# A change to a kernel

A Trainium2 kernel in raw Bass. Each change is traced through the code before it is run; then its result is given, and at the end why.

## The inputs

From the reference program:

~~~python
kernel_name = 'mk_gnn_ffn_d4_gnn_r32_e10b88'
~~~

The reference program's inputs, by name, type and shape:

~~~text
x: float32 [3125, 256]
src: int32 [53125]
dst: int32 [53125]
edge_attr_8: float32 [53125, 8]
edge_weight: float32 [53125]
L0_gnn_W: float32 [4, 256, 64]
L0_gnn_a_src: float32 [4, 64, 1]
L0_gnn_a_dst: float32 [4, 64, 1]
L0_ffn_router_w: float32 [8, 256]
L0_ffn_w1: float32 [8, 256, 256]
L0_ffn_b1: float32 [8, 256]
L0_ffn_w2: float32 [8, 256, 256]
L0_ffn_b2: float32 [8, 256]
L1_gnn_W_rel: float32 [256, 256]
L1_gnn_b_rel: float32 [256]
L1_gnn_W_root: float32 [256, 256]
L1_gnn_gamma: float32 [256]
L1_gnn_beta: float32 [256]
L1_ffn_W1: float32 [256, 1024]
L1_ffn_b1: float32 [1024]
L1_ffn_Wg: float32 [1024, 8]
L1_ffn_bg: float32 [8]
L1_ffn_Wd: float32 [8, 1024, 256]
L1_ffn_bd: float32 [8, 256]
L2_gnn_W1: float32 [256, 256]
L2_gnn_as1: float32 [256]
L2_gnn_ad1: float32 [256]
L2_gnn_b1: float32 [256]
L2_gnn_W2: float32 [256, 256]
L2_gnn_as2: float32 [256]
L2_gnn_ad2: float32 [256]
L2_gnn_b2: float32 [256]
L2_gnn_W3: float32 [256, 256]
L2_gnn_as3: float32 [256]
L2_gnn_ad3: float32 [256]
L2_gnn_b3: float32 [256]
L2_ffn_Wr: float32 [256, 8]
L2_ffn_br: float32 [8]
L2_ffn_ln_g: float32 [8, 256]
L2_ffn_ln_b: float32 [8, 256]
L2_ffn_W1: float32 [8, 256, 1024]
L2_ffn_b1: float32 [8, 1024]
L2_ffn_W2: float32 [8, 1024, 256]
L2_ffn_b2: float32 [8, 256]
L3_gnn_c1_w1: float32 [256, 256]
L3_gnn_c1_b1: float32 [256]
L3_gnn_c1_w2: float32 [256, 256]
L3_gnn_c1_b2: float32 [256]
L3_gnn_c1_g: float32 [256]
L3_gnn_c1_b: float32 [256]
L3_gnn_bn1_g: float32 [256]
L3_gnn_bn1_b: float32 [256]
L3_gnn_c2_w1: float32 [256, 256]
L3_gnn_c2_b1: float32 [256]
L3_gnn_c2_w2: float32 [256, 256]
L3_gnn_c2_b2: float32 [256]
L3_gnn_c2_g: float32 [256]
L3_gnn_c2_b: float32 [256]
L3_gnn_bn2_g: float32 [256]
L3_gnn_bn2_b: float32 [256]
L3_ffn_Wr: float32 [256, 8]
L3_ffn_br: float32 [8]
L3_ffn_W1: float32 [8, 256, 512]
L3_ffn_b1: float32 [8, 512]
L3_ffn_W2: float32 [8, 512, 256]
L3_ffn_b2: float32 [8, 256]
L3_ffn_gamma: float32 [256]
L3_ffn_beta: float32 [256]
~~~

## The kernel

This version passes the check below. Parts that the changes do not touch are left out, as marked.

~~~python
from contextlib import ExitStack
import concourse.bass as bass
from concourse import mybir
F32 = mybir.dt.float32
BF16 = mybir.dt.bfloat16
I32 = mybir.dt.int32
I16 = mybir.dt.int16
U16 = mybir.dt.uint16
ALU = mybir.AluOpType
ACT = mybir.ActivationFunctionType
AX_X = mybir.AxisListType.X
RMAX = bass.bass_isa.ReduceOp.max
N, E, C = 3125, 53125, 256
P = 125
T = N // P
CH = E // P
# ... lines 17 to 23 left out
R_CH = CH // T
ROUNDS = CH // R_CH
WIN = 160
# ... lines 27 to 39 left out
    count = 0
# ... lines 41 to 54 left out
    def sb(self, name, shape, dt=F32):
        return self.stack.enter_context(self.nc.sbuf_tensor(self.tag + name, shape, dt))
    def psum(self, name, shape, dt=F32):
        return self.stack.enter_context(self.nc.psum_tensor(self.tag + name, shape, dt))
    def sem(self, name):
        self.sems.append(self.nc.alloc_semaphore(self.tag + name))
        return self.sems[-1]
# ... lines 62 to 64 left out
    def __init__(self, eng, sem, base=0):
        self.eng, self.sem, self.base, self.n = eng, sem, base, 0
# ... lines 67 to 70 left out
def tile(t):
    return bass.ds(t, 1)
# ... lines 73 to 76 left out
class Graph:
    def __init__(self, nc, stack):
        def sb(name, shape, dt=F32):
            return stack.enter_context(nc.sbuf_tensor(name, shape, dt))
# ... lines 81 to 87 left out
        self.ones = sb("ones", [128, P])
        self.range = sb("chunk_range", [P, 2, 3, 32], I32)
        self.windows = sb("windows", [P, 3, 32], I32)
        self.tiles = sb("group_tiles", [P, 3, 32], I32)
# ... lines 92 to 95 left out
        before = eng.value_load(own[:, 2, tile(j)], min_val=0, max_val=most * T)
        return rounds, before
    def chunks_of(self, eng, j, spans=True):
        first = eng.value_load(self.range[0:1, int(spans), 0, tile(j)], min_val=0, max_val=CH - 1)
        return first, *self.rounds_of(eng, j, spans)
    def tiles_of(self, eng, r):
        first = eng.value_load(self.tiles[0:1, 0, tile(r)], min_val=0, max_val=T - 1)
        count = eng.value_load(self.tiles[0:1, 1, tile(r)], min_val=1, max_val=T)
        before = eng.value_load(self.tiles[0:1, 2, tile(r)], min_val=0, max_val=T * ROUNDS)
        return first, count, before
    def windows_of(self, eng, r):
        most = -(-N // WIN)
        first = eng.value_load(self.windows[0:1, 0, tile(r)], min_val=0, max_val=N - 1)
        count = eng.value_load(self.windows[0:1, 1, tile(r)], min_val=1, max_val=most)
        before = eng.value_load(self.windows[0:1, 2, tile(r)], min_val=0, max_val=most * ROUNDS)
        return first, count, before
def window_at(nc, first, w):
    at = nc.s_assert_within(first + w * WIN, 0, N - 1, skip_runtime_bounds_check_because="a round's last window starts at or before its last destination")
    return bass.ds(at, WIN)
def tile_at(nc, first, q):
    return nc.s_assert_within(first + q, 0, T - 1, skip_runtime_bounds_check_because="the tiles of a group end at its last tile")
def visit_after(nc, g, eng, r, q, count):
    r = nc.s_assert_within(r + (q + 1) // count, 0, ROUNDS, skip_runtime_bounds_check_because="the visits of a group end with it")
    first = eng.value_load(g.tiles[0:1, 0, tile(r)], min_val=0, max_val=T - 1)
    return r, tile_at(nc, first, (q + 1) % count)
def turn_of(nc, v):
    return bass.ds(nc.s_assert_within(v % 2, 0, 1, skip_runtime_bounds_check_because="a remainder by two"), 1)
def chunk_at(nc, first, i, u=U):
    return nc.s_assert_within(first + i * u, 0, CH - 1, skip_runtime_bounds_check_because="the rounds of a tile start at or before its last chunk")
def load_graph(nc, g, src, dst, weight, x, X):
    with Phase(nc) as ph:
# ... lines 127 to 131 left out
        ends = ph.sb("ends", [P, 2, CH])
# ... lines 133 to 162 left out
        def _(pool):
# ... lines 164 to 171 left out
            pool.partition_all_reduce(ends_all[:], ends[:], P, RMAX).then_inc(joined, 1)
# ... lines 173 to 181 left out
        def _(dve):
# ... lines 183 to 194 left out
            dve.sem_inc(ends_ready, 1)
# ... lines 196 to 205 left out
            dve.sem_inc(reached, 1)
# ... lines 207 to 268 left out
    then(dve.scalar_tensor_tensor(out=var[:], in0=diff[:], scalar=0.25, in1=var[:], op0=ALU.mult, op1=ALU.add))
# ... lines 270 to 274 left out
def normalize(nc, g, X, XT, XN=None, unit_rows=False, twice=False, table=None):
    with Phase(nc) as ph:
# ... lines 277 to 340 left out
        def _(act):
            act.sem_inc(slot_kept, GT)
            act.sem_inc(kept, GT)
# ... lines 344 to 348 left out
            with act.Fori(0, NG) as i:
                for k in range(GT):
                    if XN is not None:
                        act.wait_ge(slot_ready, i * GT + k + 1)
                        act.activation(XN[:, tile(i * GT + k), :].rearrange("p a c -> p (a c)"), slot[:, k], ACT.Copy,
                                       scale=inv[:, tile(i * GT + k)] if twice else 1.0).then_inc(slot_kept, 1)
# ... lines 355 to 358 left out
        def _(pe):
            pe.sem_inc(slot_turned, GT)
# ... lines 361 to 368 left out
def project(nc, g, XT, weight, out, bias=None, relu=False, table=None, fold=(), att=None):
# ... lines 370 to 372 left out
    with Phase(nc) as ph:
# ... lines 374 to 389 left out
        def _(sp):
            sp.dma_start(w[:, :, 0:width], weight.rearrange("(h p) n -> p h n", p=128)).then_inc(loaded, 16)
            if bias is not None:
                sp.dma_start(b_row[:], bias).then_inc(loaded, 16)
            for n, (_, v) in enumerate(fold):
                sp.dma_start(vec[:, n], v.partition_broadcast(128)).then_inc(loaded, 16)
            if table:
                with sp.Fori(0, NG) as i:
                    sp.wait_ge(kept, (i + 2) * GT)
                    for dram, lo, n in table:
                        sp.dma_start(dram[bass.ds(i * GN, GN), :].rearrange("(t p) c -> p t c", p=P),
                                     out[:, bass.ds(i * GT, GT), lo:lo + n]).then_inc(stored, 16)
                sp.wait_ge(stored, 16 * NG * len(table))
        @block.vector
        def _(dve):
            dve.wait_ge(loaded, 16 * n_loads)
            then = Steps(dve, folded)
            at = width
# ... lines 408 to 420 left out
        def _(pe):
            pe.sem_inc(multiplied, GT)
# ... lines 423 to 436 left out
        def _(act):
            act.sem_inc(kept, GT)
            with act.Fori(0, NG) as i:
                for k in range(GT):
                    act.wait_ge(multiplied, (i + 1) * GT + k + 1)
                    act.activation(out[:, tile(i * GT + k), :].rearrange("p a c -> p (a c)"), acc[:, k, 0:full],
                                   ACT.Relu if relu else ACT.Copy).then_inc(kept, 1)
def supply_indices(nc, g, eng, index, index_ready, free, copy):
    def span(j):
        first, rounds, before = g.chunks_of(eng, j)
        with eng.Fori(0, rounds) as i:
            c = chunk_at(nc, first, i)
            for k in range(U):
                eng.wait_ge(free[k], before + i)
                copy(index[:, k:k + 1], g.src[:, bass.ds(c + k, 1)]).then_inc(index_ready, 1)
    with eng.Fori(0, SPANS_N) as j:
        span(j)
def gather_messages(g, pool, table, message, message_ready, index, index_ready):
    total = pool.value_load(g.range[0:1, 1, 2, SPANS_N:SPANS_N + 1], min_val=SPANS_N, max_val=-(-CH // U) * SPANS_N)
    with pool.Fori(0, total) as i:
        for k in range(U):
            pool.wait_ge(index_ready, i * U + k + 1)
# ... lines 459 to 461 left out
def aggregate(nc, g, table, AT):
    with Phase(nc) as ph:
# ... lines 464 to 467 left out
        index_ready = ph.sem("index_ready")
        message_ready = [ph.sem(f"message_ready{k}") for k in range(R_CH)]
        spread_ready = ph.sem("spread_ready")
        used = [ph.sem(f"used{k}") for k in range(R_CH)]
# ... lines 472 to 474 left out
        def _(act):
            with act.Fori(0, ROUNDS) as r:
                before = g.windows_of(act, r)[2]
                for k in range(R_CH):
                    act.wait_ge(used[k], before)
                    act.copy(index[:, k:k + 1], g.src[:, bass.ds(r * R_CH + k, 1)]).then_inc(index_ready, 1)
        @block.gpsimd
        def _(pool):
            with pool.Fori(0, ROUNDS) as r:
                for k in range(R_CH):
                    pool.wait_ge(index_ready, r * R_CH + k + 1)
# ... lines 486 to 489 left out
        def _(dve):
            dve.memset(AT[:], 0.0).then_inc(added, 1)
            with dve.Fori(0, ROUNDS) as r:
                first, count, before = g.windows_of(dve, r)
                with dve.Fori(0, count) as w:
                    window = window_at(nc, first, w)
                    for k in range(R_CH):
                        dve.wait_ge(used[k], before + w)
                        dve.tensor_scalar(spread[:, k], g.iota[:, window], g.dstf[:, bass.ds(r * R_CH + k, 1)],
                                          g.weight[:, bass.ds(r * R_CH + k, 1)], ALU.is_equal, ALU.mult).then_inc(spread_ready, 1)
                    dve.wait_ge(used[R_CH - 1], before + w + 1)
# ... lines 501 to 504 left out
        def _(pe):
            with pe.Fori(0, ROUNDS) as r:
                first, count, before = g.windows_of(pe, r)
                with pe.Fori(0, count) as w:
                    pe.wait_ge(added, before + w + 1)
                    for k in range(R_CH):
                        pe.wait_ge(spread_ready, (before + w) * R_CH + k + 1)
                        pe.wait_ge(message_ready[k], r * 16 + 16)
                        for h in range(KH):
                            last = pe.matmul(acc[:, h, 0:WIN], message[:, k, h * 128:(h + 1) * 128], spread[:, k],
                                             start=(k == 0), stop=(k == R_CH - 1))
                        last.then_inc(used[k], 1)
def finite(g, lo, hi):
    return g.iota[:, lo:hi].bitcast(BF16)
def count_edges(nc, g, counts, expert_rows):
    with Phase(nc) as ph:
        srcf = ph.sb("srcf", [P, CH + PAD])
        from_ = ph.sb("from", [P, UC, N], BF16)
        to = ph.sb("to", [P, UC, P], BF16)
        zero16 = ph.sb("zero16", [P, P], BF16)
# ... lines 525 to 528 left out
        setup = ph.sem("setup")
# ... lines 530 to 538 left out
        def _(dve):
            dve.tensor_copy(srcf[:], g.src[:]).then_inc(setup, 1)
            dve.tensor_copy(ident16[:], g.ident[0:P, 0:P]).then_inc(setup, 1)
            dve.memset(zero16[:], 0.0).then_inc(setup, 1)
            dve.memset(has_loop[:, 0:LOOPED], 1.0).then_inc(setup, 1)
            dve.memset(has_loop[:, LOOPED:T], 0.0).then_inc(setup, 1)
            dve.wait_ge(setup, 5)
            with dve.Fori(0, T) as j:
                first, rounds, before = g.chunks_of(dve, j, spans=False)
                with dve.Fori(0, rounds) as i:
                    c = chunk_at(nc, first, i, UC)
                    for k in range(UC):
                        dve.wait_ge(used[k], before + i)
                        dve.tensor_scalar(to[:, k], g.iota[:, nodes(j)], g.dstf[:, bass.ds(c + k, 1)], None,
                                          ALU.is_equal).then_inc(ready, 1)
                        dve.tensor_scalar(from_[:, k], g.iota[:, 0:N], srcf[:, bass.ds(c + k, 1)], None,
                                          ALU.is_equal).then_inc(ready, 1)
# ... lines 556 to 559 left out
        def _(pe):
            pe.wait_ge(setup, 5)
            with pe.Fori(0, T) as j:
                rounds, before = g.rounds_of(pe, j, spans=False)
                pe.wait_ge(tile_kept, j)
                for b, (lo, hi) in enumerate(SPANS):
                    pe.matmul(acc[:, b, 0:hi - lo], zero16[:], finite(g, lo, hi), start=True, stop=False)
                pe.nop(nofuse=True)
                with pe.Fori(0, rounds) as i:
                    for k in range(UC):
                        pe.wait_ge(ready, (before + i) * (2 * UC) + 2 * k + 2)
                        for b, (lo, hi) in enumerate(SPANS):
                            last = pe.matmul(acc[:, b, 0:hi - lo], to[:, k], from_[:, k, lo:hi], start=False, stop=False)
                        last.then_inc(used[k], 1)
                for b, (lo, hi) in enumerate(SPANS):
                    last = pe.matmul(acc[:, b, 0:hi - lo], zero16[:], finite(g, lo, hi), start=False, stop=True)
                last.then_inc(tile_done, 1)
        @block.scalar
        def _(act):
            with act.Fori(0, T) as j:
                act.wait_ge(tile_done, j + 1)
                act.wait_ge(stored, j * 16)
                for b, (lo, hi) in enumerate(SPANS):
                    last = act.activation(total[:, lo:hi], acc[:, b, 0:hi - lo], ACT.Copy)
# ... lines 584 to 595 left out
PARTS_OF = 3
PIECES = ((0, 5), (5, 4), (9, 4), (13, 4))
def attend_edges(nc, g, table, a_dst, dst_flat, dst_row, X):
    W = C + HEADS
    GE = R_CH * P
    AW = PARTS_OF * HEADS
    NP = len(PIECES)
    with Phase(nc) as ph:
        own = ph.sb("own", [P, CH], I32)
        own16 = ph.sb("own16", [P, CH], I16)
# ... lines 606 to 611 stand in the diff
        index = ph.sb("index", [P, 2, R_CH], I32)
        message = ph.sb("message", [P, 2, R_CH, W])
        dst_all = ph.sb("dst_all", [128, 2, GE], I16)
        from_dst = ph.sb("from_dst", [P, 2, GE], BF16)
        spread = ph.sb("spread", [P, R_CH, P])
        logit = ph.sb("logit", [P, R_CH, HEADS])
# ... lines 618 to 630 left out
        row_made = ph.sem("row_made")
        row_stored = ph.sem("row_stored")
        counted = ph.sem("counted")
        setup = ph.sem("setup")
        step = ph.sem("step")
# ... lines 636 to 641 stand in the diff
        term_ready = ph.sem("term_ready")
        term_used = ph.sem("term_used")
        part_ready = ph.sem("part_ready")
        turned = ph.sem("turned")
# ... lines 646 to 648 left out
        raised = ph.sem("raised")
        scaled = ph.sem("scaled")
        spread_ready = ph.sem("spread_ready")
        spread_used = ph.sem("spread_used")
# ... lines 653 to 659 stand in the diff
        STEPS = 5
        def over_groups(eng, one):
            with eng.Fori(0, ROUNDS // 2) as i:
                for m in range(2):
                    one(i * 2 + m, i, m)
# ... lines 665 to 679 stand in the diff
            sp.wait_ge(row_made, 2)
            sp.dma_start(dst_row[0:E].rearrange("(p c) -> p c", p=P), own16[:]).then_inc(row_stored, 16)
            sp.dma_start(dst_row[E:E + GE].rearrange("(p c) -> p c", p=P), blank[:]).then_inc(row_stored, 16)
            sp.wait_ge(row_stored, 32)
            def one(r, i, m):
                sp.wait_ge(ends_done, r + 1)
                sp.dma_start(dst_all[:, m], dst_row[bass.ds(r * GE, GE)].partition_broadcast(128)).then_inc(dst_loaded[m], 16)
            over_groups(sp, one)
            for m in range(2):
                one(ROUNDS - 1 + m, ROUNDS // 2, m)
        @block.scalar
# ... lines 691 to 696 stand in the diff
                act.activation(message[:, m, :, C:W], logit[:], ACT.Exp, bias=minus[:, 0:1]).then_inc(raised, 1)
                with act.Fori(0, count) as q:
                    act.wait_ge(change_ready, before + q + 1)
# ... lines 700 to 711 stand in the diff
            act.activation(peak_of[:], peak_of[:], ACT.Exp, bias=minus[:, 0:1]).then_inc(last_done, 1)
# ... lines 713 to 719 stand in the diff
            dve.sem_inc(visit_added, 3)
            dve.sem_inc(factor_ready, 1)
            dve.memset(blank[:], 0).then_inc(row_made, 1)
            dve.wait_ge(own_loaded, 16)
# ... lines 724 to 729 stand in the diff
                then(dve.tensor_copy(a_part[:, :, n], value[:]))
                if n < PARTS_OF - 1:
                    then(dve.tensor_tensor(rest[:], value[:], a_part[:, :, n], ALU.subtract))
# ... lines 733 to 762 stand in the diff
                dve.wait_ge(term_used, r + 3)
                dve.wait_ge(landed[m], (i + 1) * (16 * R_CH))
                then(dve.tensor_tensor(logit[:], logit[:], message[:, m, :, C:W], ALU.add))
                then(dve.scalar_tensor_tensor(out=logit[:], in0=logit[:], scalar=0.2, in1=logit[:], op0=ALU.mult, op1=ALU.max))
                then(dve.tensor_tensor(logit[:], logit[:], g.weight[:, bass.ds(r * R_CH, R_CH)].unsqueeze(2).to_broadcast([P, R_CH, HEADS]), ALU.mult))
                dve.tensor_reduce(part_max[:], logit[:].rearrange("p k h -> p (k h)"), AX_X, ALU.max).then_inc(part_ready, 1)
                dve.wait_ge(turned, r + 1)
                then(dve.tensor_reduce(top[:, 1:2], small[0:1, 0:P], AX_X, ALU.max))
                dve.tensor_tensor(top[:, 0:1], top[:, 0:1], top[:, 1:2], ALU.max).then_inc(top_ready, 1)
                dve.wait_ge(peak_ready, r + 1)
                dve.tensor_scalar(minus[:], small[:, 256:257], -1.0, None, ALU.mult).then_inc(logit_ready, 1)
                then(dve.tensor_copy(peak[:], small[:, 256:257]))
                dve.wait_ge(raised, r + 1)
                for lo, n in PIECES:
# ... lines 777 to 782 stand in the diff
                    dve.wait_ge(factor_ready, v + 1)
                    dve.tensor_scalar(change[:], peak_of[:, tile(t)], peak[:, 0:1], None, ALU.subtract).then_inc(change_ready, 1)
                    after, t_after = visit_after(nc, g, dve, r, q, count)
                    spreads(after, t_after, v + 1)
                    dve.wait_ge(change_ready, v + 1)
                    dve.wait_ge(factor_ready, v + 2)
                    dve.wait_ge(spread_used, v * NP + 2 * NP)
                    dve.tensor_tensor(peak_of[:, tile(t)], peak_of[:, tile(t)], peak[:, 0:1], ALU.max).then_inc(visit_added, 1)
                    o = total[:, tile(t), :].rearrange("p a c -> p (a c)")
                    dve.scalar_tensor_tensor(out=o, in0=o, scalar=factor[:, 0:1], in1=acc[:, turn_of(nc, v), 0:W].rearrange("p a c -> p (a c)"),
# ... lines 793 to 805 stand in the diff
            f = peak_of[:].unsqueeze(2).to_broadcast([P, T, HEADS])
            then(dve.tensor_tensor(den[:], total[:, :, C:W], f, ALU.mult))
            then(dve.tensor_scalar(den[:], den[:], 1e-10, None, ALU.add))
            then(dve.reciprocal(den[:], den[:]))
            then(dve.tensor_tensor(den[:], den[:], f, ALU.mult))
            o = total[:, :, 0:C].rearrange("p t (h o) -> p t h o", h=HEADS)
            then(dve.tensor_tensor(o, o, den[:].unsqueeze(3).to_broadcast([P, T, HEADS, HO]), ALU.mult))
# ... lines 813 to 824 stand in the diff
                    one_of = from_dst[:, turn_of(nc, before + q)].rearrange("p a e -> p (a e)")
                    for k in range(R_CH):
                        last = pe.matmul(at[:, k * AW:(k + 1) * AW], one_of[:, k * P:(k + 1) * P],
                                         a_part[:, tile(t)].rearrange("p a n h -> p (a n h)"), start=False, stop=False)
                    last.then_inc(from_used, 1)
                pe.matmul(at, zero16[:, 0:P], zero16[:], start=False, stop=True).then_inc(term_ready, 1)
            def one(r, i, m, more=True):
                if more:
                    terms(r + 1, 1 - m)
                first, count, before = g.tiles_of(pe, r)
                pe.wait_ge(part_ready, r + 1)
                pe.transpose(small[0:1, 0:P], part_max[:], g.ident[0:P, 0:P]).then_inc(turned, 1)
                pe.wait_ge(top_ready, r + 1)
                pe.matmul(small[:, 256:257], g.ones[0:1, 0:P], top[:, 0:1], start=True, stop=True).then_inc(peak_ready, 1)
                with pe.Fori(0, count) as q:
                    v = before + q
                    at = acc[:, turn_of(nc, v), 0:W].rearrange("p a c -> p (a c)")
                    pe.wait_ge(visit_added, v * 2 + 1)
                    for s, (lo, n) in enumerate(PIECES):
                        pe.wait_ge(spread_ready, v * NP + s + 1)
                        pe.wait_ge(scaled, r * NP + s + 1)
                        for k in range(lo, lo + n):
                            last = pe.matmul(at, spread[:, k], message[:, m, k], start=(k == 0), stop=(k == R_CH - 1))
                        last.then_inc(spread_used, 1)
            terms(0, 0)
            over_groups(pe, one)
            one(ROUNDS - 1, ROUNDS // 2, 0, more=False)
# ... lines 852 to 859 left out
def first_largest(dve, then, values, order, pick, key, peak, n_rows):
    full = [values.shape[0], n_rows, values.shape[-1]]
    then(dve.tensor_reduce(peak, values, AX_X, ALU.max))
    then(dve.tensor_tensor(pick, values, peak.unsqueeze(2).to_broadcast(full), ALU.is_equal))
    then(dve.tensor_tensor(pick, pick, order, ALU.mult))
    then(dve.tensor_reduce(key, pick, AX_X, ALU.max))
    then(dve.tensor_tensor(pick, order, key.unsqueeze(2).to_broadcast(full), ALU.is_equal))
# ... lines 867 to 908 left out
def place(nc, g, picks, slot, plan):
    K = len(picks)
    MORE = N // UN
    with Phase(nc) as ph:
# ... lines 913 to 936 left out
        def _(pe):
# ... lines 938 to 940 left out
            pe.matmul(acc[:, 1, 0:T * NX], g.ones[0:P, :], both[:].rearrange("p t e -> p (t e)"), start=True, stop=True).then_inc(counted, 1)
        @block.vector
        def _(dve):
# ... lines 944 to 948 left out
            dve.sem_inc(picked, 1)
# ... lines 950 to 980 left out
def deal_rows(nc, XN, slot, K, dealt):
    with Phase(nc) as ph:
        index = ph.sb("index", [P, GT, K], I32)
        sent = ph.sb("sent", [P, GT, C])
        index_ready = ph.sem("index_ready")
# ... lines 986 to 989 left out
        def _(dve):
            with dve.Fori(0, NG) as i:
                for t in range(GT):
                    dve.wait_ge(stored[t], i * (16 * K))
                    dve.tensor_copy(index[:, t], slot[:, tile(i * GT + t), 0:K].rearrange("p a k -> p (a k)")).then_inc(index_ready, 1)
# ... lines 995 to 1001 left out
        def _(pool):
            with pool.Fori(0, NG) as i:
                for t in range(GT):
                    pool.wait_ge(index_ready, i * GT + t + 1)
# ... lines 1006 to 1012 left out
def collect_rows(nc, made, slot, weight, K, X, keep=None):
    R = GT * K
    BLOCKS = [(k, first, count) for k in range(K) for first, count in PARTS]
    with Phase(nc) as ph:
        index = ph.sb("index", [P, K, GT], I32)
        got = ph.sb("got", [P, R, C])
        index_ready = ph.sem("index_ready")
# ... lines 1020 to 1024 left out
        def _(act):
            with act.Fori(0, NG) as i:
                for k, first, count in BLOCKS:
                    act.wait_ge(used, i * R + k * GT + first + count)
                    act.copy(index[:, k, first:first + count],
                             slot[:, bass.ds(i * GT + first, count), k:k + 1].rearrange("p t a -> p (t a)")).then_inc(index_ready, 1)
        @block.gpsimd
        def _(pool):
            with pool.Fori(0, NG) as i:
                for n, (k, first, count) in enumerate(BLOCKS):
                    pool.wait_ge(index_ready, i * len(BLOCKS) + n + 1)
# ... lines 1036 to 1040 left out
        def _(dve):
            dve.sem_inc(used, R)
# ... lines 1043 to 1054 left out
def experts_on_units(nc, g, dealt, made, plan, w1, b1, w2, b2, hidden, gain=None, offset=None):
    HC = hidden // 128
    one_up = w1.shape[0] == 1
    with Phase(nc) as ph:
# ... lines 1059 to 1151 left out
        def _(act):
            act.dma_start(rows_in[:], unit_rows(dealt, 0)).then_inc(rows_loaded, 16)
            def expert(e, s, q, units, before):
                act.wait_ge(loaded[s], (q + 1) * 16 * n_loads)
                act.nop(nofuse=True)
                with act.Fori(0, units) as i:
# ... lines 1158 to 1162 left out
                    for h in range(KH):
                        if gain is not None:
                            act.activation(xT[:, h], turned[:, h * UN:(h + 1) * UN], ACT.Identity, bias=offset_s[:, s, h:h + 1],
                                           scale=gain_s[:, s, h:h + 1]).then_inc(xT_ready, 1)
# ... lines 1167 to 1169 left out
                    for c in range(HC):
                        act.wait_ge(up_done, v * HC + c + 1)
                        act.activation(hid[:, c], up[:, c % 4, 0:UN], ACT.Gelu, bias=b1s[:, s, c:c + 1]).then_inc(hid_ready, 1)
            over_experts(act, expert)
        @block.vector
        def _(dve):
            def expert(e, s, q, units, before):
# ... lines 1177 to 1186 left out
                dve.sem_inc(slot_free[s], 1)
# ... lines 1188 to 1201 left out
def experts(nc, g, XT, share, out, w1, b1, w2, hidden, gain=None, offset=None, pairs=4, choose=None):
    HC = hidden // 128
    with Phase(nc) as ph:
# ... lines 1205 to 1272 left out
        def _(act):
            with act.Fori(0, pairs) as q:
                for s in range(2):
# ... lines 1276 to 1279 left out
                    with act.Fori(0, NG) as i:
# ... lines 1281 to 1283 left out
                        for first, count in PARTS:
                            for c in range(HC):
                                act.wait_ge(up_done, unit * UP + n + 1)
                                act.activation(hid[:, c, first * P:(first + count) * P], up[:, n % 3, 0:count * P], ACT.Gelu,
                                               bias=b1s[:, s, c:c + 1]).then_inc(hid_ready, 1)
                                n += 1
        @block.vector
        def _(dve):
            with dve.Fori(0, pairs) as q:
                for s in range(2):
# ... lines 1294 to 1310 left out
                    dve.sem_inc(slot_free[s], 1)
def dense_features(nc, g, inputs, bias, out):
    M = len(inputs)
    with Phase(nc) as ph:
# ... lines 1315 to 1322 left out
        def _(sp):
            for m, (weight, _) in enumerate(inputs):
                sp.dma_start(w[:, m], weight.rearrange("(h p) n -> p h n", p=128)).then_inc(loaded, 16)
            sp.dma_start(b[:], bias).then_inc(loaded, 16)
# ... lines 1327 to 1340 left out
        def _(act):
            act.sem_inc(kept, 4)
            act.wait_ge(loaded, 16 * (M + 1))
            with act.Fori(0, NG) as i:
                for n in range(4):
                    o, (first, count) = n // 2, PARTS[n % 2]
                    act.wait_ge(multiplied, i * 4 + n + 1)
                    act.activation(out[:, o, nodes(i * GT + first, count)], acc[:, n, 0:count * P], ACT.Identity,
                                   bias=b[:, o:o + 1]).then_inc(kept, 1)
def norm_over_nodes(nc, g, F, gamma, beta, relu, add=None):
    with Phase(nc) as ph:
# ... lines 1352 to 1357 left out
        scale = ph.sb("scale", [128, KH])
# ... lines 1359 to 1397 left out
        def _(act):
# ... lines 1399 to 1405 left out
            for h in range(KH):
                act.activation(F[:, h], F[:, h], ACT.Relu if relu else ACT.Identity, bias=shift[:, h:h + 1],
                               scale=scale[:, h:h + 1]).then_inc(normed, 1)
# ... lines 1409 to 1440 left out
def hidden_logits(nc, g, XT, w1, b1, wg, bg, logits):
    hidden = w1.shape[-1]
    HC = hidden // 128
    with Phase(nc) as ph:
# ... lines 1445 to 1493 left out
        def _(act):
            act.wait_ge(loaded, 64)
            with act.Fori(0, NG) as i:
                for m, (first, count) in enumerate(PARTS):
                    act.wait_ge(gate_done, i * 2)
                    for c in range(HC):
                        act.wait_ge(up_done, i * UP + m * HC + c + 1)
                        act.activation(hid[:, m, c, 0:count * P], up[:, c % 4, 0:count * P], ACT.Gelu,
                                       bias=b1s[:, c:c + 1]).then_inc(hid_ready, 1)
# ... lines 1503 to 1514 left out
def attend_nodes(nc, g, counts, XT, weight, a_src, a_dst, bias, out):
    W = 6
    with Phase(nc) as ph:
# ... lines 1518 to 1531 left out
        count = ph.sb("count", [P, 3, N], U16)
# ... lines 1533 to 1568 left out
        def over_tiles(eng, one, begin=0):
# ... lines 1570 to 1574 left out
        def _(sp):
# ... lines 1576 to 1578 left out
            sp.dma_start(b_all[:], bias.partition_broadcast(P)).then_inc(loaded, 16)
            def one(t, i, k):
                sp.wait_ge(count_free, t + 1)
                sp.dma_start(count[:, k % 3], counts[nodes(t), :]).then_inc(count_ready[k % 3], 16)
            over_tiles(sp, one)
        @block.vector
        def _(dve):
            dve.sem_inc(count_free, 3)
            dve.sem_inc(acc_free, 2)
# ... lines 1588 to 1606 left out
            def mask(t, i, k, before=None):
                s = k % 2
                dve.wait_ge(count_ready[k % 3], (i * 2 + k // 3 + 1) * 16)
                dve.tensor_scalar(pen[:], count[:, k % 3], 0.0, -BIG, ALU.is_equal, ALU.mult).then_inc(pen_made, 1)
# ... lines 1611 to 1625 left out
            def one(t, i, k, begins=True, masks=True, ends=True):
                s = k % 2
                if begins:
                    leaky(t, k)
                if masks:
                    mask(t + 1, i, k + 1, before=t)
                dve.wait_ge(raised, t + 1)
                dve.tensor_tensor_reduce(out=e[:, s], in0=e[:, s], in1=count[:, k % 3], scale=1.0, scalar=0.0, op0=ALU.mult,
                                         op1=ALU.add, accum_out=den[:, s:s + 1]).then_inc(weighed, 1)
                dve.wait_ge(weighed, t + 1)
                dve.tensor_scalar(den[:, s:s + 1], den[:, s:s + 1], 1e-16, None, ALU.add).then_inc(count_free, 1)
                dve.wait_ge(count_free, t + 4)
                dve.reciprocal(den[:, s:s + 1], den[:, s:s + 1]).then_inc(den_ready, 1)
                if ends:
                    end(t - 1, k - 1, through=t)
# ... lines 1641 to 1662 left out
        def _(act):
            def spread_low(t, k):
                act.wait_ge(masked, t + 1)
                act.wait_ge(leaky_ready, t)
                act.activation(e_low[:], e[:, k % 2], ACT.Identity, bias=low[:, tile(t)], scale=0.2).then_inc(e_low_ready, 1)
            def exponents(t, k):
# ... lines 1669 to 1671 left out
                act.activation(e[:, s], e[:, s], ACT.Exp, bias=minus[:, s:s + 1]).then_inc(raised, 1)
# ... lines 1673 to 1679 left out
            def one(t, k, coming=2):
                keep(t, 0, 4)
                if coming > 0:
                    exponents(t + 1, k + 1)
                keep(t, 4, RUNS - 1)
                if coming > 1:
                    spread_low(t + 2, k + 2)
                keep(t, RUNS - 1, RUNS)
            for b, (lo, hi) in enumerate(SPANS):
                act.wait_ge(s_done, b + 1)
                act.activation(S[:, lo:hi], banks[b % GT][:, 0:hi - lo], ACT.Copy).then_inc(s_kept, 1)
            act.wait_ge(s_kept, len(SPANS))
            act.sem_inc(h_kept, GT)
# ... lines 1693 to 1711 left out
        def _(pe):
            pe.sem_inc(projected, GT)
# ... lines 1714 to 1728 left out
            def one(t, i, k):
                s = k % 2
                pe.wait_ge(weighed, t + 1)
                for r in range(RUNS):
                    pe.wait_ge(run_kept, t * RUNS + max(r - 3, 0))
                    for a in range(4 * r, min(4 * r + 4, T)):
                        last = pe.transpose(turned[:, r % 4, (a % 4) * P:(a % 4 + 1) * P], e[:, s, a * P:(a + 1) * P], g.ident[0:P, 0:P])
                    last.then_inc(run_turned, 1)
                pe.wait_ge(acc_free, t + 1)
                for r in range(RUNS):
                    pe.wait_ge(run_kept, t * RUNS + r + 1)
                    for a in range(4 * r, min(4 * r + 4, T)):
                        last = pe.matmul(acc[:, s, 0:C], eT[:, r % 4, a % 4], H[:, a, 0:C], start=(a == 0), stop=(a == T - 1))
                    last.then_inc(run_used, 1)
            over_tiles(pe, one)
def gelu_rows(nc, g, R, XT=None, X=None):
    with Phase(nc) as ph:
# ... lines 1746 to 1757 left out
        if XT is not None:
            @block.tensor
            def _(pe):
                pe.sem_inc(slot_turned, GT)
# ... lines 1762 to 1769 left out
            def _(dve):
                dve.sem_inc(kept, GT)
# ... lines 1772 to 1776 left out
        else:
            @block.vector
            def _(dve):
                dve.sem_inc(slot_turned, GT)
# ... lines 1781 to 1786 left out
def route_whole(nc, g, XT, weight, bias, number, share):
    with Phase(nc) as ph:
# ... lines 1789 to 1816 left out
        def _(sp):
            sp.dma_start(w[:], weight.rearrange("(h p) n -> p h n", p=128)).then_inc(loaded, 16)
            sp.dma_start(b[:, 0], bias).then_inc(loaded, 16)
# ... lines 1820 to 1823 left out
        def _(pe):
# ... lines 1825 to 1830 left out
            pe.matmul(acc[:, 64:66], g.ones[0:1, :], top2[:, 0], start=True, stop=True).then_inc(multiplied, 1)
# ... lines 1832 to 1837 left out
        def _(dve):
# ... lines 1839 to 1864 left out
            dve.sem_inc(top_ready, 1)
            dve.wait_ge(multiplied, 2)
            then(dve.tensor_copy(share[:], acc[:, 64:66].unsqueeze(1).to_broadcast([P, T, 2])))
def route_biases(nc, g, number, share, bias, out):
    with Phase(nc) as ph:
# ... lines 1870 to 1874 left out
        def _(sp):
            for n in range(2):
                e = sp.value_load(number[0:1, n:n + 1], min_val=0, max_val=NX - 1)
                sp.dma_start(b[:, n], bias[bass.ds(e, 1), :].rearrange("a c -> (a c)").partition_broadcast(P)).then_inc(loaded, 16)
# ... lines 1879 to 1885 left out
def add_layer_norm(nc, g, R, gamma, beta, X, result):
    with Phase(nc) as ph:
# ... lines 1888 to 1921 left out
        def _(act):
# ... lines 1923 to 1925 left out
            with act.Fori(0, NG) as i:
                for k in range(GT):
                    t = i * GT + k
                    o = R[:, tile(t), :].rearrange("p a c -> p (a c)")
                    act.activation(o, o, ACT.Identity, bias=minus[:, tile(t)], scale=rstd[:, tile(t)]).then_inc(normed, 1)
        @block.vector
        def _(dve):
# ... lines 1933 to 1941 left out
            dve.sem_inc(scales_ready, 1)
# ... lines 1943 to 2000 left out
def build(nc, arrays, begin=0, end=8):
    d = {name: nc.dram_tensor("in_" + name, a.shape, mybir.dt.from_np(a.dtype), kind="ExternalInput").ap()
         for name, a in arrays.items()}
    result = nc.dram_tensor("out", (N, C), F32, kind="ExternalOutput").ap()
    table = nc.dram_tensor("node_table", (N, C), F32, kind="Internal").ap()
    edge_table = nc.dram_tensor("edge_table", (N, C + HEADS), F32, kind="Internal").ap()
    dst_row = nc.dram_tensor("dst_row", (E + R_CH * P,), I16, kind="Internal").ap()
    scratch = tuple(nc.dram_tensor(name, ((UNITS_MOST + 1) * UN, C), F32, kind="Internal").ap() for name in ("dealt", "made"))
    counts = nc.dram_tensor("edge_counts", (N, N), U16, kind="Internal").ap()
    with ExitStack() as top:
        X = top.enter_context(nc.sbuf_tensor("X", [P, T, C], F32))
        XT = top.enter_context(nc.sbuf_tensor("XT", [128, KH, N], F32))
        g = Graph(nc, top)
        load_graph(nc, g, d["src"], d["dst"], d["edge_weight"], d["x"], X)
        if begin <= 0 < end:
            normalize(nc, g, X, XT)
            with ExitStack() as st:
# ... lines 2018 to 2022 left out
                attend_edges(nc, g, edge_table, a_dst, d["dst_flat"], dst_row, X)
# ... lines 2024 to 2060 left out
        if begin <= 5 < end:
            with ExitStack() as st:
# ... lines 2063 to 2065 left out
                project(nc, g, XT, d["L2_ffn_Wr"], logits, bias=d["L2_ffn_br"])
                sparse_experts(nc, g, logits, XN, X, scratch, K=2, hidden=4 * C, w1=d["L2_ffn_W1"], b1=d["L2_ffn_b1"],
                               w2=d["L2_ffn_W2"], b2=d["L2_ffn_b2"], gain=d["L2_ffn_ln_g"], offset=d["L2_ffn_ln_b"])
        if begin <= 6 < end:
            with ExitStack() as st:
# ... lines 2071 to 2073 left out
                for n in "12":
                    c = "L3_gnn_c" + n
                    with ExitStack() as s2:
                        H = s2.enter_context(nc.sbuf_tensor("H3" + n, [P, T, C], F32))
                        project(nc, g, XT if n == "1" else F, d[c + "_w1"], H, bias=d[c + "_b1"], relu=True, table=((table, 0, C),))
# ... lines 2079 to 2083 left out
        if begin <= 7 < end:
            with ExitStack() as st:
# ... lines 2086 to 2091 left out
                experts(nc, g, XT, share, XN, d["L3_ffn_W1"], d["L3_ffn_b1"], d["L3_ffn_W2"], 2 * C, pairs=1,
                        choose=lambda eng, s: eng.value_load(number[0:1, s:s + 1], min_val=0, max_val=NX - 1))
# ... lines 2094 to 2102 left out
~~~

## The check

Each version is built for the chip and then run in the instruction-level simulator with its race detector on. The run must end, and the outputs must be finite and agree with the reference within bounds. A version can fail by a data race, a semaphore race, a deadlock, NaN or inf, wrong values, a read of memory that it has not written, or a refusal by the build. The simulator fills memory that was never written with NaN and refuses most reads of bytes that still belong to an earlier tile. The race detector takes semaphore waits and drains, with what follows from them, as order. Queue order serves between TensorE's matmuls and transposes, except in the row-tile case below; on another engine it does not order a compute instruction's write after an earlier compute instruction's read, whatever the distance. It also counts as data races, when nothing orders them, two engines on one PSUM bank and 32-partition quadrant, reads included; two matmuls from different row tiles of one tiling mode into one bank and quadrant; and two Pool instructions in which different Q7 cores both read or both write the same 16 partitions, the cores being counted from each operand's start partition. A wait on an engine's compute instruction covers its earlier compute instructions. Most reads of SBUF or PSUM bytes last written under another tensor's name are refused, padding included.

## Change 1, to the kernel above

~~~diff
--- before.py
+++ after.py
@@ -606,6 +606,7 @@
         blank = ph.sb("blank", [P, R_CH], I16)
         node_i = ph.sb("node_i", [P, T], I32)
         node = ph.sb("node", [P, T])
+        far = ph.sb("far", [P, GE], BF16)
         rest = ph.sb("rest", [P, T, HEADS])
         a_part = ph.sb("a_part", [P, T, PARTS_OF, HEADS], BF16)
         zero16 = ph.sb("zero16", [P, R_CH * AW], BF16)
@@ -636,6 +637,7 @@
         index_ready = ph.sem("index_ready")
         landed = [ph.sem(f"landed{m}") for m in range(2)]
         dst_loaded = [ph.sem(f"dst_loaded{m}") for m in range(2)]
+        far_ready = ph.sem("far_ready")
         from_ready = ph.sem("from_ready")
         from_used = ph.sem("from_used")
         ends_done = ph.sem("ends_done")
@@ -653,7 +655,6 @@
         change_ready = ph.sem("change_ready")
         factor_ready = ph.sem("factor_ready")
         visit_added = ph.sem("visit_added")
-        group_done = ph.sem("group_done")
         last_ready = ph.sem("last_ready")
         last_done = ph.sem("last_done")
         block = ph.block()
@@ -665,15 +666,25 @@
         @block.gpsimd
         def _(pool):
             pool.iota(node_i[:], pattern=[[P, T]], base=0, channel_multiplier=1).then_inc(counted, 1)
-            def one(r, i, m):
-                pool.wait_ge(index_ready, r + 1)
-                pool.wait_ge(group_done, r + 1)
-                pool.nop(nofuse=True)
-                for k in range(R_CH):
+            def rows_of(r, m, lo, n):
+                for k in range(lo, lo + n):
                     pool.indirect_dma_start(message[:, m, k, :], None, table,
                                             bass.IndirectOffsetOnAxis(ap=index[:, m, k:k + 1], axis=0)).then_inc(landed[m], 16)
-            over_groups(pool, one)
-            one(ROUNDS - 1, ROUNDS // 2, 0)
+            def one(r, m):
+                pool.wait_ge(index_ready, r + 1)
+                ended = pool.value_load(g.tiles[0:1, 2, tile(r - 1)], min_val=1, max_val=T * ROUNDS)
+                for s, (lo, n) in enumerate(PIECES):
+                    pool.wait_ge(spread_used, ended * NP + s + 1)
+                    pool.nop(nofuse=True)
+                    rows_of(r, m, lo, n)
+            for m in range(2):
+                pool.wait_ge(index_ready, m + 1)
+                pool.nop(nofuse=True)
+                rows_of(m, m, 0, R_CH)
+            with pool.Fori(1, ROUNDS // 2) as i:
+                for m in range(2):
+                    one(i * 2 + m, m)
+            one(ROUNDS - 1, 0)
         @block.sync
         def _(sp):
             sp.dma_start(own[:], dst_flat).then_inc(own_loaded, 16)
@@ -691,6 +702,19 @@
         def _(act):
             def indices(r, m):
                 act.copy(index[:, m], g.src[:, bass.ds(r * R_CH, R_CH)]).then_inc(index_ready, 1)
+            def ends(r, t, v):
+                act.wait_ge(from_used, v + 1)
+                act.activation(far[:], dst_all[0:P, turn_of(nc, r)].rearrange("p a e -> p (a e)"), ACT.Abs, bias=node[:, tile(t)]).then_inc(far_ready, 1)
+                act.wait_ge(far_ready, v + 1)
+                act.activation(from_dst[:, turn_of(nc, v)].rearrange("p a e -> p (a e)"), far[:], ACT.Relu, scale=-1.0,
+                               bias=g.ones[0:P, 0:1]).then_inc(from_ready, 1)
+                act.wait_ge(from_ready, v + 1)
+            def ends_of(r, m, i):
+                first, count, before = g.tiles_of(act, r)
+                act.wait_ge(dst_loaded[m], i * 16 + 16)
+                with act.Fori(0, count) as q:
+                    ends(r, tile_at(nc, first, q), before + q)
+                act.sem_inc(ends_done, 1)
             def exponents(r, m):
                 _, count, before = g.tiles_of(act, r)
                 act.wait_ge(logit_ready, r + 1)
@@ -700,12 +724,15 @@
                     act.wait_ge(visit_added, (before + q) * 2 + 3)
                     act.activation(factor[:], change[:], ACT.Exp).then_inc(factor_ready, 1)
             def one(r, i, m):
+                ends_of(r + 1, 1 - m, i + m)
                 act.wait_ge(landed[m], (i + 1) * (16 * R_CH))
                 act.nop(nofuse=True)
                 indices(r + 2, m)
                 exponents(r, m)
             for m in range(2):
                 indices(m, m)
+            act.wait_ge(setup, 2)
+            ends_of(0, 0, 0)
             over_groups(act, one)
             exponents(ROUNDS - 1, 0)
             act.wait_ge(last_ready, 1)
@@ -713,7 +740,7 @@
         @block.vector
         def _(dve):
             then = Steps(dve, setup)
-            dve.sem_inc(from_used, 1)
+            dve.sem_inc(from_used, 2)
             dve.sem_inc(spread_used, NP)
             dve.sem_inc(ends_done, 2)
             dve.sem_inc(term_used, 2)
@@ -724,6 +751,7 @@
             dve.tensor_copy(own16[:], own[:]).then_inc(row_made, 1)
             dve.wait_ge(counted, 1)
             then(dve.tensor_copy(node[:], node_i[:]))
+            then(dve.tensor_scalar(node[:], node[:], -1.0, None, ALU.mult))
             then(dve.memset(zero16[:], 0.0))
             for n in range(PARTS_OF):
                 value = a_dst if n == 0 else rest
@@ -733,30 +761,14 @@
             then(dve.memset(total[:], 0.0))
             then(dve.memset(peak_of[:], -BIG))
             then(dve.memset(top[:], -BIG))
-            def ends(r, t, v):
-                dve.tensor_scalar(from_dst[:, turn_of(nc, v)].rearrange("p a e -> p (a e)"),
-                                  dst_all[0:P, turn_of(nc, r)].rearrange("p a e -> p (a e)"), node[:, tile(t)], None, ALU.is_equal).then_inc(from_ready, 1)
-            def ends_after(r):
-                _, count, before = g.tiles_of(dve, r)
-                with dve.Fori(0, count) as q:
-                    dve.wait_ge(from_used, before + q + 1)
-                    after, t = visit_after(nc, g, dve, r, q, count)
-                    ends(after, t, before + q + 1)
-                dve.wait_ge(from_ready, before + count + 1)
-                dve.sem_inc(ends_done, 1)
             def spreads(r, t, v):
                 for s, (lo, n) in enumerate(PIECES):
                     dve.wait_ge(spread_used, v * NP + s + 1)
                     dve.tensor_tensor(spread[:, lo:lo + n], g.iota[:, nodes(t)].unsqueeze(1).to_broadcast([P, n, P]),
                                       g.dstf[:, bass.ds(r * R_CH + lo, n)].unsqueeze(2).to_broadcast([P, n, P]),
                                       ALU.is_equal).then_inc(spread_ready, 1)
-            def one(r, i, m, more=True):
+            def one(r, i, m):
                 then = Steps(dve, step, r * STEPS)
-                if more:
-                    dve.wait_ge(dst_loaded[1 - m], (i + m + 1) * 16)
-                    dve.wait_ge(dst_loaded[m], (i + 2) * 16)
-                    ends_after(r + 1)
-                first, count, before = g.tiles_of(dve, r)
                 dve.wait_ge(term_ready, r + 1)
                 dve.tensor_reduce(logit[:], term[:, m, 0:R_CH * AW].rearrange("p (k n h) -> p k h n", k=R_CH, n=PARTS_OF),
                                   AX_X, ALU.add).then_inc(term_used, 1)
@@ -777,6 +789,7 @@
                     rows_of = message[:, m, lo:lo + n]
                     o = rows_of[:, :, 0:C].rearrange("p k (h o) -> p k h o", h=HEADS)
                     dve.tensor_tensor(o, o, rows_of[:, :, C:W].unsqueeze(3).to_broadcast([P, n, HEADS, HO]), ALU.mult).then_inc(scaled, 1)
+                first, count, before = g.tiles_of(dve, r)
                 with dve.Fori(0, count) as q:
                     t = tile_at(nc, first, q)
                     v = before + q
@@ -793,13 +806,9 @@
                                              op0=ALU.mult, op1=ALU.add).then_inc(visit_added, 1)
                     dve.wait_ge(visit_added, v * 2 + 5)
             first, count, before = g.tiles_of(dve, 0)
-            dve.wait_ge(dst_loaded[0], 16)
-            dve.wait_ge(dst_loaded[1], 16)
-            ends(0, first, 0)
-            ends_after(0)
             spreads(0, first, 0)
             over_groups(dve, one)
-            one(ROUNDS - 1, ROUNDS // 2, 0, more=False)
+            one(ROUNDS - 1, ROUNDS // 2, 0)
             dve.sem_inc(last_ready, 1)
             dve.wait_ge(last_done, 1)
             then = Steps(dve, step, ROUNDS * STEPS)
@@ -813,12 +822,12 @@
             then(dve.tensor_tensor(X[:], X[:], total[:, :, 0:C], ALU.add))
         @block.tensor
         def _(pe):
-            pe.wait_ge(setup, 4 + 2 * PARTS_OF)
+            pe.wait_ge(setup, 5 + 2 * PARTS_OF)
             def terms(r, m):
                 first, count, before = g.tiles_of(pe, r)
                 at = term[:, m, 0:R_CH * AW]
                 pe.wait_ge(term_used, r + 1)
-                pe.matmul(at, zero16[:, 0:P], zero16[:], start=True, stop=False).then_inc(group_done, 1)
+                pe.matmul(at, zero16[:, 0:P], zero16[:], start=True, stop=False)
                 with pe.Fori(0, count) as q:
                     t = tile_at(nc, first, q)
                     pe.wait_ge(from_ready, before + q + 1)
~~~

### Trace

1. Hunks in order.
- `far` [P, GE] BF16 is added (2125 × 2 = 4250 bytes a partition).
- `far_ready` is added and `group_done` removed.
- Pool: rounds 0 and 1 gather on `index_ready` alone. Later rounds wait on `spread_used` piece by piece.
- Scalar: `ends` and `ends_of` are added, using `far`, `from_dst`, `dst_all`, `from_used`, `from_ready`, `ends_done`.
- Vector: `from_used` starts at 2, `node` is negated, and `ends` and `ends_after` go, with their waits on `dst_loaded`, `from_used` and `from_ready`. `tiles_of` moves down.
- Tensor: the setup count becomes `5 + 2 * PARTS_OF`, and the `group_done` increment goes.

2. Constants: P=125, T=25, CH=425, ROUNDS=25, R_CH=17, GE=2125, NP=4. Setup steps: node copy 1, negation 2, `zero16` 3, three part copies and two subtractions 8, three memsets 11. That equals 5+6. Scalar's `act.wait_ge(setup, 2)` therefore covers the negated `node`.

3. Is the new arithmetic right? `far` = |dst − node|, an integer up to 3124. In bf16, 0 stays 0, 1 stays 1, and larger values stay above 1. Relu(1 − far) is 1 at equality and 0 elsewhere. `g.ones[0:P, 0:1]` is fp32, filled before this phase. Abs and Relu sit in the exp set by the Trainium skill's ScalarE activation page. Bias as a [P,1] pointer is legal, and so is a 2-byte-aligned slot at 4250 bytes. The printed tensors are far from the 208 KiB limit.

4. Do `far` and `from_dst` have safe reuse? At v=0 Scalar needs `from_used` ≥ 1, at v=1 ≥ 2, both from the Vector increment of 2. At v=2 it needs 3, which is Tensor's visit 0, the last reader of slot 0. `far` is rewritten at v+1 after `act.wait_ge(from_ready, v + 1)`, and its own Relu read follows `far_ready`. Tensor's first increment of `from_used` follows `from_ready` 1, hence Vector's increment. These counts hold.

5. `dst_all` reads: round 0 waits `dst_loaded[0]` ≥ 16. In `one(r,i,m)` with r=0, slot 1 needs 16. With r=1 (i=0, m=1), slot 0 needs 32, the load of round 2. With r=23 (i=11, m=1), slot 0 needs 12·16+16 = 208, its 13th load, round 24. SP loads round 2 only after `ends_done` ≥ 3, after `ends_of(0)`. Scalar's `sem_inc` follows the wait on its last Relu, so the slot is free.

6. Pool's new gate: for r=2, `ended` = tiles[2, 1] = visits of round 0, at least 1. `spread_used` starts at 4, so piece s of the last visit (ended−1) brings it to 4·ended + s + 1, exactly the threshold. That matmul waited on `scaled`, hence Vector's scaling and Scalar's exponent write. A middle round r=12 reads `before` of round 11, the end of round 10, also slot 0. The last, r=24, reads index 23, the end of round 22. Rounds 0 and 1 write unused slots. `index_ready` ≥ r+1 gives the index list, and Scalar rewrites it only after `landed`. No overlap arises.

7. Can the engines block? Scalar in round r first does `ends_of(r+1)`, needing Tensor's `terms(r+1)`. That is first in Tensor's `one(r)`, and needs `term_used` ≥ r+2, Vector's reduction of round r−1. Tensor's `one(r-1)` needs Scalar's exponents of r−1, already issued. Gathers of r need only round r−2. SP's load of r+1 needs `ends_done` ≥ r+2, from `ends_of(r-1)`. No cycle.

8. Orders Vector lost with its waits on `from_used`: `part_max` is covered by `turned`, `top` by `peak_ready`, `minus` and `logit` by `raised`, `acc` by `spread_used` and `visit_added`, and `term` by `term_ready` and `term_used`. `tiles_of` feeds only the visit loop in the printed lines.

9. What went with the removed `dst_loaded` waits? The old Vector code had `dve.wait_ge(dst_loaded[m], (i + 2) * 16)`. At r=23 (i=11, m=1) that is `dst_loaded[1]` ≥ 208. Slot 1 gets rounds 1, 3, ..., 23 (12 loads, 192) and round 25 from `one(ROUNDS - 1 + m, ...)` with m=1, the 13th, making 208. SP still issues it: `ends_done` ≥ 26 is met after `ends_of(23)`.

10. Who waits for that load now? Scalar's waits on slot 1 run i=0..11 with m=0, thresholds up to 11·16+16 = 192. Its 208 wait is on slot 0. SP has no wait after the loop, and nothing printed in Vector or Tensor names `dst_loaded`. So the last write into `dst_all[:, 1]` and its 16 increments have no observer. The wait for round 24's load does not help: the DMA page of the Trainium skill says DMAs on one queue complete in no fixed order, and only the full semaphore count shows landing.

11. What follows at the phase end? `Phase` keeps `self.sems`, which points to semaphores being cleared or given back, and the later phases reuse the SBUF bytes of `dst_all`. Its exit lies in left-out lines. An engine barrier orders engines, not an unobserved DMA of SP, which agrees with `sp.wait_ge(stored, 16 * NG * len(table))` closing `project`. The load probably lands early in time, but the detector goes by order. A clear of `dst_loaded[1]` would be unordered with the increments, and this comes before a later tensor writes those bytes.

12. Weighing: arithmetic, slots, gather thresholds and progress all close. The open fault is round 25's load with no waiter. Its first expected report is on the semaphore at the phase exit, and a data race on the reused bytes ranks second. A pass remains possible if the unseen exit waits for outstanding DMAs. The forecast is a semaphore race.

Verdict before the run: it fails with a semaphore race (chance of passing: 27 in 100).

### Result

The version failed with a semaphore race.

~~~text
SemaphoreRace: Pool (I-3328) clears semaphore 110:p4_dst_loaded1 from 208 to 0 but is not ordered after these increments of it, which may then land after it:
  SP (I-1342) (incremented it to 208)
~~~

## Trying a fix

Steps 9 to 11 found it: SP (I-1342) is round 25's load, the thirteenth on `dst_loaded[1]` (208), and no wait covers it before Pool's clear of semaphore 110. SP must wait for the full count after its last load, as `project` does for `stored`.

~~~diff
--- before.py
+++ after.py
@@ -699,4 +699,5 @@
             for m in range(2):
                 one(ROUNDS - 1 + m, ROUNDS // 2, m)
+            sp.wait_ge(dst_loaded[1], (ROUNDS // 2 + 1) * 16)
         @block.scalar
         def _(act):
~~~

The new wait asks for (12 + 1) * 16 = 208, exactly what the thirteen loads of slot 1 give, so it cannot block once they land. It covers the write and the increments before SP leaves the block. Slot 0 already has Scalar's wait for 208. The remaining risk is a second fault hidden behind this report, such as a data race or a wrong value; the other counts in the trace hold, so a pass is likely. Chance of passing: 92 in 100.

The patched version passed the check.

The run confirms that a wait for 208 on `dst_loaded[1]` removes the reported race, and the check finds no second fault behind it; the patched version was not run on a chip. It cures the fault: SP now observes the data and the increments. The change is kept whole, but SP ends only once a load that nobody reads has landed. Waiting for 208 at the end of Scalar is an untested alternative.

## Why change 1 failed

The rule comes from the message: a clear must be ordered after every earlier increment of the semaphore. The DMA page of the Trainium skill adds that only the full count shows that all data landed. Until the change, Vector's look-ahead wait at i=11, m=1 gave that order. It stood before `ends_after(24)`, whose last visit looked ahead with `ends` to round 25 and so read that padding. After the change no engine reads it.

On a chip nothing orders the data write or the increments before the phase ends. A late one could disturb a reused semaphore or reused bytes. About three rounds of work follow the issue, so actual harm is unclear (not run).

The trace in hindsight. Steps 9 and 10 decided it, and both hold: 13 loads on slot 1 against a highest remaining wait that covers 12. Also recounted and found right: setup 11, `ends_done` 26 after `ends_of(23)`, and the gather threshold 4·`ended` + s + 1. Step 11 rested on left-out `Phase` lines for the clear, and its remark that the load probably lands early was a guess. The message settles that the exit clears without ordering this increment. Step 11's second fault, the late write into reused bytes, got no report of its own; in the patched version SP's wait covers that write as well.

To carry over. When a change moves or deletes the consumer's waits on a DMA semaphore, recount the loads on each slot against the highest remaining wait, including a final prefetch whose data nobody reads.
